# A change to a kernel

A Trainium2 kernel in raw Bass. Each change is traced through the code before it is run; then its result is given, and at the end why.

## The inputs

From the reference program:

~~~python
kernel_name = 'mk_vit_tower_cls_d2_tok_img256_r4_68784e'
~~~

The reference program's inputs, by name, type and shape:

~~~text
x: float32 [128, 1, 96, 96]
cls_tok: float32 [1, 1, 64]
L0_tok_W: float32 [7, 64]
L0_tok_b: float32 [64]
L0_attn_base_phases: float32 [2048, 64]
L0_attn_Wk1: float32 [64, 64]
L0_attn_bk1: float32 [64]
L0_attn_Wk2: float32 [64, 32]
L0_attn_bk2: float32 [32]
L0_attn_Wq1: float32 [64, 64]
L0_attn_bq1: float32 [64]
L0_attn_Wq2: float32 [64, 32]
L0_attn_bq2: float32 [32]
L0_attn_Wvc: float32 [64, 64]
L0_attn_bvc: float32 [64]
L0_attn_Wvp: float32 [64, 64]
L0_attn_bvp: float32 [64]
L0_attn_Wg1: float32 [64, 16]
L0_attn_bg1: float32 [16]
L0_attn_Wg2: float32 [16, 2]
L0_attn_bg2: float32 [2]
L0_attn_ln_g: float32 [64]
L0_attn_ln_b: float32 [64]
L0_attn_Wo: float32 [64, 64]
L0_attn_bo: float32 [64]
L0_ffn_Wg: float32 [8, 64]
L0_ffn_bg: float32 [8]
L0_ffn_W1: float32 [8, 256, 64]
L0_ffn_b1: float32 [8, 256]
L0_ffn_W2: float32 [8, 64, 256]
L0_ffn_b2: float32 [8, 64]
L1_attn_nu_log: float32 [64]
L1_attn_theta_log: float32 [64]
L1_attn_gamma_log: float32 [64]
L1_attn_B_re: float32 [64, 64]
L1_attn_B_im: float32 [64, 64]
L1_attn_C_re: float32 [64, 64]
L1_attn_C_im: float32 [64, 64]
L1_ffn_ln1_w: float32 [64]
L1_ffn_ln2_w: float32 [64]
L1_ffn_wq: float32 [64, 64]
L1_ffn_wk: float32 [32, 64]
L1_ffn_wv: float32 [32, 64]
L1_ffn_wo: float32 [64, 64]
L1_ffn_router_w: float32 [8, 64]
L1_ffn_w1: float32 [8, 170, 64]
L1_ffn_w2: float32 [8, 64, 170]
L1_ffn_w3: float32 [8, 170, 64]
~~~

## The kernel

This version passes the check below. Parts that the changes do not touch are left out, as marked.

~~~python
import numpy as np
import concourse.bass as bass
from concourse import mybir
from contextlib import ExitStack
F32 = mybir.dt.float32
F32R = mybir.dt.float32r
ALU = mybir.AluOpType
ACT = mybir.ActivationFunctionType
AX = mybir.AxisListType
B = 128
D = 64
L = 65
T = 5
NT = L // T
TOK = T * B
HALF = TOK // 2
E = 8
# ... lines 18 to 25 left out
def need(eng, sem, value):
    if not isinstance(value, int) or value > 0:
        eng.wait_ge(sem, value)
def take_waits(eng, taken):
    eng.sem_inc(taken, 1)
class Room:
# ... lines 32 to 34 left out
    def sb(self, name, shape, dt=F32):
        return self.ctx.enter_context(self.nc.sbuf_tensor(f"{self.phase}_{name}", shape, dt))
    def ps(self, name, rows, cols):
        banks = -(-cols // 512)
        return self.ctx.enter_context(self.nc.psum_tensor(f"{self.phase}_{name}", [rows, banks * 512], F32))
# ... lines 40 to 46 left out
class Chain:
# ... lines 48 to 57 left out
    def link(self, ins):
        ins.then_inc(self.sem, 1)
        self.k += 1
        self.eng.wait_ge(self.sem, self.i * self.per + (self.total + self.k))
# ... lines 62 to 67 left out
def norm_statistics(dve, chain, src, cen, sq, stats, rstd_asked, eps=EPS_LN):
    mean, var = stats[:, 0, :], stats[:, 1, :]
    chain.link(dve.tensor_reduce(mean, src, axis=AX.X, op=ALU.add))
# ... lines 71 to 73 left out
    chain.link(dve.tensor_reduce(var, sq, axis=AX.X, op=ALU.add))
    dve.tensor_scalar(var, var, 1.0 / D, eps, ALU.mult, ALU.add).then_inc(rstd_asked, 1)
# ... lines 76 to 78 left out
def products_unread(pe, psum, early, c, n, cols=512):
# ... lines 80 to 85 left out
def rstd_step(pool, stats, minus_half, rstd_asked, rstd_ready, n):
    pool.wait_ge(rstd_asked, n)
    pool.tensor_tensor(stats[:, 2, :], stats[:, 1, :], minus_half[:, 0:T], ALU.pow).then_inc(rstd_ready, 1)
# ... lines 89 to 110 left out
def tokenizer(nc, x, dram_early, dram_middle, dram_late, dram_turns, early, middle, late, turns_first, h,
              minus_half, nT, late_in):
    NR = 32
    QUADS = 4
    GROUP = QUADS * QUADS
    GROUPS = B // GROUP
    ec, _ = columns(EARLY)
    with ExitStack() as ctx:
        def sb(name, shape, dt=F32):
            return ctx.enter_context(nc.sbuf_tensor(name, shape, dt))
        def sem(name):
            return ctx.enter_context(nc.semaphore(name))
        images = [sb(f"images{n}", [IMG, GROUP, IMG]) for n in range(GROUPS)]
        filtered = [sb(f"filtered{k}", [128, QUADS, IMG]) for k in range(2)]
        Y = sb("rows_done", [IMG, NR, B])
        Z = sb("maps", [128, GRID * B])
        psF = [ctx.enter_context(nc.psum_tensor(f"ps_rows{k}", [128, 512], F32)) for k in range(2)]
        psT = [ctx.enter_context(nc.psum_tensor(f"ps_turned{k}", [IMG, QUADS, 128], F32)) for k in range(2)]
# ... lines 129 to 132 left out
        rows_mm, rows_out, turned, turned_out = (sem(n) for n in ("rows_mm", "rows_out", "turned", "turned_out"))
        cols_mm, cols_out, tok_mm, tok_out, cls_out, half_set, ones = (
            sem(n) for n in ("cols_mm", "cols_out", "tok_mm", "tok_out", "cls_out", "half_set", "ones"))
        first = slice(ec["rowsT"].start, ec["ident"].stop)
        rest = slice(ec["ident"].stop, None)
        with nc.Block() as block:
            @block.sync
            def _(sp):
                sp.dma_start(early[:, first], dram_early[:, first]).then_inc(rows_in, 16)
                for n in range(GROUPS):
                    sp.dma_start(images[n][:, :, :], x[:, n * GROUP:(n + 1) * GROUP, :]).then_inc(x_in[n], 16)
                sp.dma_start(early[:, rest], dram_early[:, rest]).then_inc(early_in, 16)
            @block.gpsimd
            def _(pool):
                pool.memset(minus_half[:, :], -0.5).then_inc(half_set, 1)
                pool.wait_ge(half_set, 1)
                pool.memset(nT[D:, :], 1.0).then_inc(ones, 1)
                pool.wait_ge(early_in, 16)
                pool.dma_start(middle[:, :], dram_middle).then_inc(late_in, 16)
                pool.dma_start(late[:, :], dram_late).then_inc(late_in, 16)
                pool.dma_start(turns_first[:, :, :], dram_turns[:, 0:T, :]).then_inc(late_in, 16)
            @block.tensor
            def _(pe):
# ... lines 156 to 163 left out
                def turn(n):
# ... lines 165 to 168 left out
                    last.then_inc(turned, 1)
# ... lines 170 to 191 left out
            def _(act):
                for n in range(GROUPS):
                    act.wait_ge(rows_mm, n + 1)
                    need(act, turned, n - 1)
# ... lines 196 to 201 left out
            def _(dve):
                for n in range(GROUPS):
                    dve.wait_ge(turned, n + 1)
                    into = Y[:, :, n * GROUP:(n + 1) * GROUP].rearrange("c r (q b) -> c r q b", q=QUADS)
                    dve.tensor_copy(into, psT[n % 2][:, :, :].rearrange("c b (q r) -> c r q b", r=NR)).then_inc(turned_out, 1)
# ... lines 207 to 214 left out
def pieces():
    return [(0, 512), (512, TOK - 512)]
HALF_B = B // 2
def attention0(nc, early, h, n_all, minus_half, nT, late_in, first):
    c, _ = columns(EARLY)
    with ExitStack() as ctx:
        sb = Room(nc, ctx, "attention0").sb
# ... lines 222 to 232 stand in the diff
        room = Room(nc, ctx, "project0")
        sb, ps = room.sb, room.ps
        cen, stats = [sb(f"cen{k}", [B, T, D]) for k in range(3)], [sb(f"stats{k}", [B, 3, T]) for k in range(3)]
        sq = sb("sq", [B, T, D])
        tanh1, tanh2 = [sb(f"tanh1{k}", [128, TOK]) for k in range(2)], [sb(f"tanh2{k}", [128, 2, HALF]) for k in range(2)]
        gate_w, gate_b, gate_p = sb("gate_w", [B, NG]), sb("gate_b", [B, 1]), sb("gate_p", [B, T, NG])
        first = sb("first", [1, 2])
# ... lines 240 to 242 left out
        (step, cen_set, sq_set, rstd_asked, rstd, n_set, T_mm, nT_set, A_mm, tanh1_set, B_mm, tanh2_set,
         phi_set, G_mm, gate_p_set, gate_set, gate_w_set, first_set, table) = room.sems(
            "step cen_set sq_set rstd_asked rstd n_set T_mm nT_set A_mm tanh1_set B_mm tanh2_set "
# ... lines 246 to 248 left out
        with nc.Block() as block:
            @block.gpsimd
            def _(pool):
                pool.memset(first[:, 0:1], 0.0).then_inc(first_set, 1)
                for g in range(NT):
                    rstd_step(pool, stats[g % 3], minus_half, rstd_asked, rstd, g + 1)
            @block.vector
            def _(dve):
                chain = Chain(dve, step)
                def centre(g):
                    mean = stats[g % 3][:, 0, :]
# ... lines 260 to 262 left out
                    dve.tensor_tensor(cen[g % 3][:, :, :], tile, over_width(mean), ALU.subtract).then_inc(cen_set, 1)
                def variance(g):
                    var = stats[g % 3][:, 1, :]
                    dve.wait_ge(sq_set, g + 1)
                    chain.link(dve.tensor_reduce(var, sq[:, :, :], axis=AX.X, op=ALU.add))
                    dve.tensor_scalar(var, var, 1.0 / D, EPS_LN, ALU.mult, ALU.add).then_inc(rstd_asked, 1)
                def normalise(g):
                    dve.wait_ge(rstd, g + 1)
                    dve.tensor_tensor(n_all[:, g * T:(g + 1) * T, :], cen[g % 3][:, :, :], over_width(stats[g % 3][:, 2, :]),
                                      ALU.mult).then_inc(n_set, 1)
                def gate(g):
# ... lines 274 to 278 left out
                    dve.tensor_reduce(gate_diff[:, g * T:(g + 1) * T], gate_p[:, :, :], axis=AX.X, op=ALU.add).then_inc(gate_set, 1)
# ... lines 280 to 285 left out
                dve.tensor_tensor(gate_w[:, :], wg2[:, 0:NG], wg2[:, NG:], ALU.subtract).then_inc(gate_w_set, 1)
                dve.tensor_tensor(gate_b[:, :], bg2[:, 0:1], bg2[:, 1:2], ALU.subtract).then_inc(gate_w_set, 1)
# ... lines 288 to 308 left out
                dve.tensor_scalar(gate_diff[:, :], gate_diff[:, :], gate_b[:, 0:1], None, ALU.add).then_inc(gate_set, 1)
            @block.scalar
            def _(act):
                def square(g):
                    act.wait_ge(cen_set, g + 1)
                    need(act, rstd_asked, g)
                    act.activation(sq[:, :, :], cen[g % 3][:, :, :], ACT.Square).then_inc(sq_set, 1)
                def keep_norm(g):
                    act.wait_ge(T_mm, g + 1)
                    act.copy(at(nT, g)[0:D, :], psT[:, 0:TOK]).then_inc(nT_set, 1)
# ... lines 319 to 329 left out
                act.activation(first[:, 1:2], first[:, 0:1], ACT.Tanh).then_inc(table, 1)
# ... lines 331 to 343 left out
            def _(pe):
# ... lines 345 to 363 left out
                def second_layer(g):
# ... lines 365 to 367 left out
                    for half in range(2):
                        for x in range(2):
                            rows = slice(D * x, D * x + D)
                            last = pe.matmul(psB[D * half:D * half + D, x, :], early[rows, c["wkq2"]][:, rows],
                                             hidden[rows, :, HALF_B * half:HALF_B * half + HALF_B], start=True, stop=True)
# ... lines 373 to 384 left out
def reduced_angle(dve, chain, ang, turns, quarter, half_pi):
    two_pi = (6.28125, 1.93500518798828125e-3, float(2 * np.pi - 6.28125 - 1.93500518798828125e-3))
    magic = 1.5 * 2 ** 23
    chain.link(dve.tensor_scalar(turns, ang, 1 / (2 * PI), quarter, ALU.mult, ALU.add))
    chain.link(dve.tensor_scalar(turns, turns, magic, None, ALU.add))
    chain.link(dve.tensor_scalar(turns, turns, magic, None, ALU.subtract))
    for part in two_pi:
# ... lines 392 to 398 stand in the diff
        sb, ps = room.sb, room.ps
        kf, qf = ([sb(f"{name}_feat{k}", [128, HB, L]) for k in range(2)] for name in ("key", "query"))
        nTb = sb("nT_batches", [128, BG, L])
        val, score = sb("values", [128, BG, D]), sb("scores", [128, BG, L])
        ang, turns = sb("ang", [128, L]), sb("turns", [128, L])
        cs_norm, th = sb("cs_norm", [128, L]), sb("gate_tanh", [B, L])
        psV, psS, psO = ps("psV", L, BG * D), ps("psS", L, 1024), [ps(f"psO{k}", 128, HB * L) for k in range(2)]
        psV = psV[:, :].rearrange("s (b d) -> s b d", d=D)
        psS = psS[:, :].rearrange("s (k n) -> s k n", k=2)
        (c_blank, c_step, c_feat, c_nTb, c_V, c_val, c_S, c_score, c_O, c_out, c_ang, c_cs, c_tanh, c_tab, moved_set, added, c_norm, c_diag) = room.sems(
            "blank step feat nTb V val S score O out ang cs tanh tab moved added norm diag")
        def group(x, i):
            return phi[:, x, :].rearrange("p (t b) -> p t b", b=HALF_B)[:, :, i * HB:(i + 1) * HB]
        with nc.Block() as block:
            @block.gpsimd
            def _(pool):
# ... lines 415 to 418 left out
                for g in range(NT):
                    need(pool, added, g)
                    tokens = slice(g * T, (g + 1) * T)
                    pool.tensor_tensor(n_all[:, tokens, :], n_all[:, tokens, :],
                                       early[:, c["bo0"]].unsqueeze(1).to_broadcast([B, T, D]), ALU.add).then_inc(moved_set, 1)
                    pool.wait_ge(moved_set, g + 1)
                    pool.tensor_tensor(h[:, tokens, :], h[:, tokens, :], n_all[:, tokens, :], ALU.add).then_inc(added, 1)
# ... lines 426 to 432 stand in the diff
            @block.scalar
            def _(act):
                act.activation(th[:, :], gate_diff[:, :], ACT.Tanh, scale=0.5).then_inc(c_tanh, 1)
                def features(i):
                    need(act, c_S, i - 1)
                    for x, dst in enumerate((kf, qf)):
                        act.activation(dst[i % 2][:, :, :].rearrange("p b t -> p t b"), group(x, i), ACT.Sin,
# ... lines 440 to 449 left out
                act.activation(cs[:, :], ang[:, :], ACT.Sin).then_inc(c_cs, 1)
# ... lines 451 to 455 left out
            def _(pe):
# ... lines 457 to 462 left out
                def scores(i):
                    pe.wait_ge(c_feat, i * 2 + 2)
                    need(pe, c_score, i * 2)
                    for j in range(HB):
                        for half in range(2):
                            rows = slice(D * half, D * half + D)
# ... lines 469 to 488 left out
                    scores(i + 1)
                outputs(NBG - 1)
            @block.vector
            def _(dve):
                chain = Chain(dve, c_step)
                def angles():
                    chain.link(dve.tensor_copy(ang[:, :], early[:, c["phase"]]))
# ... lines 496 to 501 stand in the diff
                    need(dve, c_V, i)
                    samples = nT[:, :].rearrange("p (t x b) -> p t x b", x=2, b=HALF_B)[:, :, :, i * HB:(i + 1) * HB]
                    dve.tensor_copy(nTb[:, :, :].rearrange("p (x b) t -> p t x b", x=2), samples).then_inc(c_nTb, 1)
                def weigh_scores(i):
                    dve.wait_ge(c_S, i + 1)
                    need(dve, c_O, i)
                    for k in range(2):
                        dve.tensor_tensor(score[0:L, k * HB:(k + 1) * HB, :],
                                          psS[:, k, 0:HB * L].rearrange("s (b t) -> s b t", t=L),
                                          early[0:L, c["causal0"]].unsqueeze(1).to_broadcast([L, HB, L]),
# ... lines 512 to 518 left out
                take_norm(1)
                dve.wait_ge(c_cs, 1)
                dve.tensor_tensor(cs_norm[:, :], cs[:, :], early[:, c["pos_norm"]], ALU.mult).then_inc(c_norm, 1)
                dve.wait_ge(c_blank, 2)
                for i in range(0, NBG - 2):
                    weigh_scores(i)
                    take_norm(i + 2)
                    keep_outputs(i)
# ... lines 527 to 533 stand in the diff
    with ExitStack() as ctx:
        room = Room(nc, ctx, "combine0")
# ... lines 536 to 542 stand in the diff
        next_cen, next_sq, next_n, next_stats = (sb("next_" + name, [B, n, D if n == T else T])
                                                 for name, n in (("cen", T), ("sq", T), ("n", T), ("stats", 3)))
        psP = ps("psP", 128, W * B)
# ... lines 546 to 560 stand in the diff
                pool.memset(halves[:, :], -0.5).then_inc(half_set, 1)
                pool.wait_ge(half_set, 1)
                for g, (t0, n) in enumerate(TILES):
                    pool.wait_ge(rstd_asked, g + 1)
                    pool.tensor_tensor(stats[g % 2][:, 2, 0:n], stats[g % 2][:, 1, 0:n], halves[:, 0:n], ALU.pow).then_inc(rstd, 1)
                pool.wait_ge(next_asked, 1)
                pool.tensor_tensor(next_stats[:, 2, :], next_stats[:, 1, :], halves[:, 0:T], ALU.pow).then_inc(next_rstd, 1)
                pool.wait_ge(late_in, 48)
            @block.vector
            def _(dve):
                chain = Chain(dve, step)
                def sums(g):
                    t0, n = TILES[g]
                    dve.wait_ge(P_mm, g + 1)
                    need(dve, Q_mm, g - 1)
                    before = z[(g - 1) % 2][:, TILES[g - 1][1] - 1, :] if g else None
                    for k in range(n):
                        values, turn = psP[:, k * B:(k + 1) * B], cs[:, t0 + k:t0 + k + 1]
                        if before is None:
                            ins = dve.tensor_scalar(z[g % 2][:, k, :], values, turn, None, ALU.mult)
                        else:
                            ins = dve.scalar_tensor_tensor(z[g % 2][:, k, :], values, turn, before, ALU.mult, ALU.add)
                        if k < n - 1:
                            chain.link(ins)
                        else:
                            ins.then_inc(z_set, 1)
                            dve.wait_ge(z_set, g + 1)
# ... lines 588 to 601 stand in the diff
                    dve.wait_ge(sq_set, g + 1)
                    chain.link(dve.tensor_reduce(var, sq[:, 0:n, :], axis=AX.X, op=ALU.add))
# ... lines 604 to 609 stand in the diff
                                      ALU.mult).then_inc(normed_set, 1)
                def residual(g):
                    t0, n = TILES[g]
                    dve.wait_ge(W_mm, g + 1)
                    dve.tensor_tensor(h[:, t0:t0 + n, :], h[:, t0:t0 + n, :], psW[0][:, 0:n, :], ALU.add).then_inc(added, 1)
                def centre_next():
                    mean, tile = next_stats[:, 0, :], h[:, 0:T, :]
                    dve.wait_ge(added, 2)
                    chain.link(dve.tensor_reduce(mean, tile, axis=AX.X, op=ALU.add))
                    chain.link(dve.tensor_scalar(mean, mean, 1.0 / D, None, ALU.mult))
                    dve.tensor_tensor(next_cen[:, :, :], tile, over(mean, T), ALU.subtract).then_inc(next_centred, 1)
                def variance_next():
                    var = next_stats[:, 1, :]
                    dve.wait_ge(next_squared, 1)
                    chain.link(dve.tensor_reduce(var, next_sq[:, :, :], axis=AX.X, op=ALU.add))
                    dve.tensor_scalar(var, var, 1.0 / D, EPS_LN, ALU.mult, ALU.add).then_inc(next_asked, 1)
                def normalise_next():
                    dve.wait_ge(next_rstd, 1)
                    dve.tensor_tensor(next_n[:, :, :], next_cen[:, :, :], over(next_stats[:, 2, :], T), ALU.mult).then_inc(next_set, 1)
                def low_next():
                    dve.wait_ge(next_hi, 1)
# ... lines 631 to 669 stand in the diff
                    need(act, W_mm, g - 1)
                    rows, pairs = (slice(0, D), 1) if n == 1 else (slice(0, 128), n // 2)
                    act.activation(normedT[g % 2][rows, 0:pairs, :].rearrange("p k b -> p (k b)"), psN[rows, 0:pairs * B],
                                   ACT.Identity, bias=early[rows, c["lnb"]], scale=early[rows, c["lng"]]).then_inc(NT_set, 1)
                def square(g):
                    n = TILES[g][1]
                    act.wait_ge(cen_set, g + 1)
                    need(act, rstd_asked, g)
                    act.activation(sq[:, 0:n, :], cen[g % 2][:, 0:n, :], ACT.Square).then_inc(sq_set, 1)
                contents(0)
                positions(0)
                for g in range(N + 2):
                    if g + 1 < N:
                        contents(g + 1)
                    if 2 <= g:
                        turned(g - 2)
                    if g < N:
                        square(g)
                    if g + 1 < N:
                        positions(g + 1)
                    if g == N:
# ... lines 691 to 693 left out
                act.copy(first[:, :, 0:D].bitcast(F32R), next_n[:, :, :]).then_inc(next_hi, 1)
            @block.tensor
            def _(pe):
                def position_values(g):
                    t0, n = TILES[g]
                    need(pe, z_set, g)
                    for begin in range(0, n * B, 512):
                        m = min(512, n * B - begin)
                        last = pe.matmul(psP[:, begin:begin + m], early[:, c["wvp"]],
                                         nT[:, t0 * B + begin:t0 * B + begin + m], start=True, stop=True)
                    last.then_inc(P_mm, 1)
                def contents(g):
                    t0, n = TILES[g]
                    need(pe, con_set, g)
                    for k in range(n):
# ... lines 709 to 720 stand in the diff
                def turn(g):
                    n = TILES[g][1]
                    pe.wait_ge(normed_set, g + 1)
                    need(pe, NT_set, g)
                    if n == 1:
                        last = pe.transpose(psN[0:D, 0:B], normed[g % 2][:, 0, :], ident)
                    else:
                        for k in range(n // 2):
                            last = pe.transpose(psN[:, k * B:(k + 1) * B],
                                                normed[g % 2][:, 2 * k:2 * k + 2, :].rearrange("b t d -> b (t d)"), ident)
                    last.then_inc(N_mm, 1)
                def projection(g):
                    n = TILES[g][1]
# ... lines 734 to 761 left out
def top_two(dve, chain, val, room, descend, big):
    eq, ranked, left, best, first, second, m1, m2 = room
    for at, (values, place, top) in enumerate(((val, first, m1), (left, second, m2))):
        over = lambda x: x.unsqueeze(2).to_broadcast([B, T, E])
        yield from chain.spread(dve.tensor_reduce(top, values, axis=AX.X, op=ALU.max))
        yield from chain.spread(dve.tensor_tensor(eq, values, over(top), ALU.is_equal))
        yield from chain.spread(dve.tensor_tensor(ranked, eq, descend, ALU.mult))
        yield from chain.spread(dve.tensor_reduce(best, ranked, axis=AX.X, op=ALU.max))
# ... lines 770 to 773 left out
def over_bodies(body, chain=None, per=0):
# ... lines 775 to 780 left out
def moe(nc, layer, late, early, src, resid, out, minus_half, first, shares, ahead=None):
# ... lines 782 to 784 left out
    PAIRS = E // 2
# ... lines 786 to 828 left out
    with ExitStack() as ctx:
        room = Room(nc, ctx, f"moe{layer}")
        sb, ps = room.sb, room.ps
# ... lines 832 to 835 left out
        cen, sq, stats = sb("cen", [B, T, D]), sb("sq", [B, T, D]), sb("stats", [B, 3, T])
# ... lines 837 to 859 left out
        if ahead:
# ... lines 861 to 863 left out
            psO, psI, W = psU[3], psY_both, 2 * D
            lc = columns(LATE)[0]
            powers = early[:, ec["descend"]][:, E - T:E]
        ident = early[:, ec["ident"]]
        TURNS = [(0, T)] if layer == 0 else [(0, 4), (4, T)]
# ... lines 869 to 874 left out
        def turned_ps(t, last):
            if layer == 1 and last and t == T - 1:
                return psU[2][:, 0:2 * D]
            t0 = max(t0 for t0, _ in TURNS if t0 <= t)
# ... lines 879 to 905 left out
        with nc.Block() as block:
            @block.gpsimd
            def _(pool):
# ... lines 909 to 911 left out
                def add_pairs(j):
                    need(pool, out_mm, j * PARTS)
                    for p in (1, 2, 3):
                        pool.wait_ge(weighed, j * PAIRS + (p + 1))
                        need(pool, summed, (j * SUMS + (p - 1)) if p > 1 else 0)
                        for half in range(2):
                            cols = slice(half * HALF, half * HALF + HALF)
                            into, before = y_sum[:, cols], (y_sum if p > 1 else y[:, 0, :])[:, cols]
                            ins = pool.tensor_tensor(into, before, y[:, p, cols], ALU.add)
# ... lines 921 to 932 left out
                if ahead:
                    pool.memset(ahead.into[0:D, 2 * W:], 0.0).then_inc(zeros, 1)
# ... lines 935 to 937 left out
                pool.sem_inc(rstd, 1)
# ... lines 939 to 948 left out
                if layer == 1:
                    add_first(NT - 1)
                    pool.sem_inc(half_added, 1)
            @block.sync
            def _(sp):
# ... lines 954 to 956 left out
                for g in range(NT):
# ... lines 958 to 964 left out
                    for p in range(PAIRS):
                        need(sp, weighed, (g - 1) * PAIRS + (p + 1) if g else 0)
                        for side in range(2):
                            sp.dma_start(share[64 * side:64 * side + 64, p, :].rearrange("d (t b) -> d t b", b=B),
                                         shares[g % 2][:, 2 * p + side, :].unsqueeze(0).to_broadcast([64, T, B])).then_inc(share_in[p], 16)
# ... lines 970 to 974 left out
            def _(act):
# ... lines 976 to 987 left out
                def keep_transposed(g, part):
                    t0, t1 = TURNS[part]
                    act.wait_ge(T_mm, g * PARTS + (part + 1))
                    take_waits(act, act_taken)
                    act.copy(nTr[g % 2][:, t0 * B:t1 * B], psM[:, 0:(t1 - t0) * B]).then_inc(nTr_set, 1)
# ... lines 993 to 998 left out
                def read_out(j, part, last=False):
                    t0, t1 = TURNS[part]
# ... lines 1001 to 1097 left out
            def _(dve):
                chain = Chain(dve, step)
                def norm(g):
                    past, into = (0, nrm) if g < NT else (NT, ahead.n_tile[g - NT])
                    tile = src[:, bass.ds((g - past) * T, T), :]
                    mean, var = stats[:, 0, :], stats[:, 1, :]
# ... lines 1104 to 1126 left out
                def over(x):
                    return x.unsqueeze(2).to_broadcast([B, T, E])
# ... lines 1129 to 1180 left out
                        yield from chain.spread(dve.tensor_tensor(S["first"], S["first"], over(V["rec"]), ALU.mult))
                        yield from chain.spread(dve.tensor_tensor(S["second"], S["second"], over(V["w2"]), ALU.mult))
                        dve.tensor_tensor(dst, S["first"], S["second"], ALU.add).then_inc(routed, 1)
# ... lines 1184 to 1186 left out
                        yield from chain.spread(dve.tensor_tensor(S["first"], S["ranked"], over(V["best"]), ALU.is_equal))
# ... lines 1188 to 1193 left out
                        yield from chain.spread(dve.tensor_tensor(S["first"], S["first"], S["second"], ALU.add))
# ... lines 1195 to 1199 left out
                        yield from chain.spread(dve.tensor_tensor(S["first"], S["first"], S["val"], ALU.mult))
# ... lines 1201 to 1203 left out
                        dve.tensor_tensor(dst, S["first"], over(V["rec"]), ALU.mult).then_inc(routed, 1)
                    yield
                    dve.wait_ge(routed, g + 1)
                def weigh(j, p, last=False):
# ... lines 1208 to 1214 left out
                    for psum, cols in turns:
                        into, by = y[:, p, cols], share[:, p, cols]
                        if len(turns) == 1:
                            into, by = (x.rearrange("d (x n) -> d x n", x=2) for x in (into, by))
                        if layer == 0:
                            ins = dve.scalar_tensor_tensor(into, psum, late[:, c["b2"]][:, p:p + 1], by, ALU.add, ALU.mult)
                        else:
                            ins = dve.tensor_tensor(into, psum, by, ALU.mult)
# ... lines 1223 to 1233 left out
                def last_outputs(j):
# ... lines 1235 to 1239 left out
                    turned = [(0, 4, psM[:, 0:8 * D]), (4, T, psU[2][:, 0:2 * D])] if layer == 1 else [(0, T, psM[:, 0:2 * T * D])]
                    for side in range(2):
                        for t0, t1, psum in turned:
                            tile = resid[:, j * T + t0:j * T + t1, :]
                            ins = dve.tensor_tensor(tile, tile, psum.rearrange("b (t x d) -> b t x d", x=2, d=D)[:, :, side, :], ALU.add)
# ... lines 1245 to 1304 left out
            def _(pe):
                def transposes(g, part):
                    t0, t1 = TURNS[part]
# ... lines 1308 to 1345 left out
                def down(j, p, last=False):
# ... lines 1347 to 1355 left out
                    psum = outputs_ps(p, last)
# ... lines 1357 to 1360 left out
                def turn_out(j, part, last=False):
                    t0, t1 = (0, T) if last else TURNS[part]
# ... lines 1363 to 1433 left out
class RecurrenceAhead:
    def __init__(self, sb, w):
        W = 2 * D
# ... lines 1437 to 1442 left out
        self.into, self.through = sb("ahead_into", [128, 3 * W]), sb("ahead_through", [128, T * D])
        self.last_through = sb("ahead_last_through", [128, D])
        self.n_tile = [sb(f"ahead_n_tile{k}", [B, T, D]) for k in range(2)]
def recurrence(nc, early, h, x, minus_half, ahead, n_next):
    ec, _ = columns(EARLY)
    W, AHEAD = 2 * D, len(ahead.n_tile)
    with ExitStack() as ctx:
        room = Room(nc, ctx, "recur")
        sb, ps = room.sb, room.ps
        lam, out_w, into, through, last_through, n_tile = (
            ahead.lam, ahead.out_w, ahead.into, ahead.through, ahead.last_through, ahead.n_tile)
        nT = [sb(f"nT{k}", [128, 3, B]) for k in range(2)]
        cen, stats = [sb(f"cen{k}", [B, T, D]) for k in range(3)], [sb(f"stats{k}", [B, 3, T]) for k in range(3)]
        sq = sb("sq", [B, T, D])
# ... lines 1457 to 1464 left out
        ident = early[:, ec["ident"]]
        with nc.Block() as block:
# ... lines 1467 to 1539 left out
            def _(dve):
                chain = Chain(dve, step)
                def centre(g):
                    mean = stats[g % 3][:, 0, :]
# ... lines 1544 to 1547 left out
                def variance(g):
                    var = stats[g % 3][:, 1, :]
                    dve.wait_ge(sq_set, g + 1 - AHEAD)
                    chain.link(dve.tensor_reduce(var, sq[:, :, :], axis=AX.X, op=ALU.add))
                    dve.tensor_scalar(var, var, 1.0 / D, EPS_LN, ALU.mult, ALU.add).then_inc(rstd_asked, 1)
                def normalise(g):
                    dve.wait_ge(rstd, g + 1 - AHEAD)
                    need(dve, T_mm, g - 1)
                    dve.tensor_tensor(n_tile[g % 2][:, :, :], cen[g % 3][:, :, :], over_width(stats[g % 3][:, 2, :]),
                                      ALU.mult).then_inc(n_set, 1)
# ... lines 1558 to 1563 left out
                def centre_next():
                    mean, tile = next_stats[:, 0, :], h[:, 0:T, :]
# ... lines 1566 to 1599 left out
def attention1(nc, late, early, turns_d, turns_first, h, x, minus_half, first):
    with ExitStack() as ctx:
        sb = Room(nc, ctx, "attention1").sb
        nT, qx, kx = sb("nT", [128, L * B]), sb("queries", [128, L * B]), sb("keys", [128, L * B])
# ... lines 1604 to 1608 left out
def project1(nc, late, early, turns_d, turns_first, h, x, minus_half, nT, qx, kx, sides, made, n_first):
    c, ec = columns(LATE)[0], columns(EARLY)[0]
    with ExitStack() as ctx:
        room = Room(nc, ctx, "project1")
        sb, ps = room.sb, room.ps
        cen, stats = [sb(f"cen{k}", [B, T, D]) for k in range(3)], [sb(f"stats{k}", [B, 5, T]) for k in range(3)]
        sq, halves = sb("sq", [B, T, D]), sb("halves", [B, 2 * T])
# ... lines 1616 to 1618 left out
        psT, psQ, psK = ps("psT", 128, TOK), ps("psQ", 128, TOK), ps("psK", 128, TOK)
# ... lines 1620 to 1627 left out
        with nc.Block() as block:
# ... lines 1629 to 1656 left out
                pool.tensor_copy(made.unit[:, :], early[:, ec["ident"]][:, 0:L - 1]).then_inc(made_set, 1)
                pool.wait_ge(made_set, 6)
            @block.vector
            def _(dve):
                chain = Chain(dve, step)
                def centre(g):
                    mean = stats[g % 3][:, 0, :]
# ... lines 1664 to 1667 left out
                def variance(g):
                    total, var, both = stats[g % 3][:, 0, :], stats[g % 3][:, 1, :], stats[g % 3][:, 2, :]
                    dve.wait_ge(sq_set, g)
                    chain.link(dve.tensor_reduce(total, sq[:, :, :], axis=AX.X, op=ALU.add))
                    dve.tensor_scalar(var, total, 1.0 / D, EPS_LN, ALU.mult, ALU.add).then_inc(factors_asked, 1)
                    dve.tensor_scalar(both, total, (1.0 + EPS_RMS) / D, EPS_LN * EPS_RMS, ALU.mult, ALU.add).then_inc(factors_asked, 1)
                def normalise(g):
                    dve.wait_ge(factors, g)
                    need(dve, T_mm, g - 1)
                    twice_over(dve, n_tile[g % 2], cen[g % 3], stats[g % 3][:, 4, :]).then_inc(n_set, 1)
                    dve.tensor_tensor(x[:, g * T:(g + 1) * T, :], cen[g % 3][:, :, :], over_width(stats[g % 3][:, 3, :]),
                                      ALU.mult).then_inc(x_set, 1)
# ... lines 1680 to 1737 left out
                        last = pe.transpose(psT[:, t * B:(t + 1) * B], n_tile[g % 2][:, t, :], early[:, ec["ident"]])
# ... lines 1739 to 1771 left out
def heads1(nc, late, early, nT, qx, kx, sides, made):
# ... lines 1773 to 1775 left out
    QUAD = 4
# ... lines 1777 to 1779 left out
    with ExitStack() as ctx:
        room = Room(nc, ctx, "heads1")
        sb, ps = room.sb, room.ps
# ... lines 1783 to 1797 left out
        with nc.Block() as block:
            @block.gpsimd
            def _(pool):
                def keys(i):
                    need(pool, S_mm, (i - 1) * PER)
                    for hd in range(NH):
                        rows = slice(32 * hd, 32 * hd + 32)
# ... lines 1805 to 1867 left out
            def _(dve):
                for hd in (0, 1):
                    rows = slice(32 * hd, 32 * hd + 32)
# ... lines 1871 to 1884 left out
                def normalise(q):
                    dve.wait_ge(exp_set, q + 1)
                    dve.tensor_reduce(total[q % 2][:, :], prob[q % 3][:, :, :], axis=AX.X, op=ALU.add).then_inc(total_set, 1)
                    dve.wait_ge(total_set, q + 1)
                    dve.reciprocal(inv[q % 2][:, :], total[q % 2][:, :]).then_inc(inv_set, 1)
                    dve.wait_ge(inv_set, q + 1)
                    dve.tensor_tensor(prob[q % 3][:, :, :], prob[q % 3][:, :, :], over_keys(inv[q % 2][:, :]),
                                      ALU.mult).then_inc(prob_set, 1)
# ... lines 1893 to 1898 left out
            def _(act):
# ... lines 1900 to 1912 left out
                def keep_outputs(q):
                    act.wait_ge(O_mm, q + 1)
                    into = nT[:, :].rearrange("p (t b) -> p b t", b=B)[:, q * QUAD:(q + 1) * QUAD, 1:]
                    act.copy(into, psO[:, 0:QUAD * TQ].rearrange("p (b t) -> p b t", t=TQ)).then_inc(y_set, 1)
                for hd in (2, 3):
                    rows = slice(32 * hd, 32 * hd + 32)
# ... lines 1919 to 1932 left out
def output1(nc, late, early, h, x, yT, minus_half, first):
    c, ec = columns(LATE)[0], columns(EARLY)[0]
    PAIRS = [(2 * k, 2 if 2 * k + 1 < NT else 1) for k in range((NT + 1) // 2)]
    NPAIR = len(PAIRS)
    with ExitStack() as ctx:
# ... lines 1938 to 1943 left out
        ident = early[:, ec["ident"]]
        with nc.Block() as block:
            @block.tensor
            def _(pe):
# ... lines 1948 to 1956 left out
                def turn(k):
                    rows = D * PAIRS[k][1]
# ... lines 1959 to 1971 left out
            def _(act):
                for k in range(NPAIR):
                    rows = D * PAIRS[k][1]
# ... lines 1975 to 1984 left out
            def _(dve):
                for k, (g, n) in enumerate(PAIRS):
                    tile = x[:, g * T:(g + n) * T, :].rearrange("b (s t) d -> b t s d", t=T)
                    turned = psB[k % 2][:, 0:T * 128].rearrange("b (t s d) -> b t s d", s=2, d=D)[:, :, 0:n, :]
# ... lines 1989 to 2005 left out
def program(nc, x, early_d, middle_d, late_d, turns_d, out, phases=99):
    with ExitStack() as ctx:
        def sb(name, shape, dt=F32):
            return ctx.enter_context(nc.sbuf_tensor(name, shape, dt))
        early = sb("early", [128, columns(EARLY)[1]])
        late = sb("late", [128, columns(LATE)[1]])
        h = sb("h", [B, L, D])
        n_all = sb("n_all", [B, L, D])
        minus_half = sb("minus_half", [B, T])
        turns_first = sb("turns_first", [128, T, D])
        late_in = ctx.enter_context(nc.semaphore("late_in"))
        shares = nc.dram_tensor("shares", (2, T, E, B), F32, kind="Internal").ap()
        with nc.sbuf_tensor("first_tile", [B, T, 2 * D], F32) as first:
            with ExitStack() as both:
                ahead = RecurrenceAhead(lambda name, shape: both.enter_context(nc.sbuf_tensor(name, shape, F32)), late)
                with nc.sbuf_tensor("middle", [128, columns(MIDDLE)[1]], F32) as middle:
                    with nc.sbuf_tensor("attention0_nT", [128, L * B], F32) as nT:
# ... lines 2023 to 2049 left out
    rows = np.concatenate([m2 @ lo2 @ lo1, m2 @ hi2 @ lo1, m1 @ lo1, m1 @ hi1])
# ... lines 2051 to 2091 left out
    over = lambda v, n=128: np.broadcast_to(row(v), (n, np.size(v)))
# ... lines 2093 to 2141 left out
        rest = slice(REST1 * (e % 3), REST1 * (e % 3 + 1))
# ... lines 2143 to 2162 left out
~~~

## The check

Each version is built for the chip and then run in the instruction-level simulator with its race detector on. The run must end, and the outputs must be finite and agree with the reference within bounds. A version can fail by a data race, a semaphore race, a deadlock, NaN or inf, wrong values, a read of memory that it has not written, or a refusal by the build. The simulator fills memory that was never written with NaN and refuses most reads of bytes that still belong to an earlier tile. The race detector takes semaphore waits and drains, with what follows from them, as order. Queue order serves between TensorE's matmuls and transposes, except in the row-tile case below; on another engine it does not order a compute instruction's write after an earlier compute instruction's read, whatever the distance. It also counts as data races, when nothing orders them, two engines on one PSUM bank and 32-partition quadrant, reads included; two matmuls from different row tiles of one tiling mode into one bank and quadrant; and two Pool instructions in which different Q7 cores both read or both write the same 16 partitions, the cores being counted from each operand's start partition. A wait on an engine's compute instruction covers its earlier compute instructions. Most reads of SBUF or PSUM bytes last written under another tensor's name are refused, padding included.

## Change 1, to the kernel above

~~~diff
--- before.py
+++ after.py
@@ -222,11 +222,12 @@
         phi = sb("phi", [128, 2, L * HALF_B])
         gate_diff = sb("gate_diff", [B, L])
         gates = sb("gates", [B, 2, L])
+        centre = sb("centre", [128, D])
         cs = sb("cs", [128, L])
         cs_diag = sb("cs_diag", [128, L, D])
         project0(nc, early, c, h, n_all, minus_half, nT, phi, gate_diff)
-        content0(nc, early, c, h, n_all, nT, phi, gate_diff, gates, cs, cs_diag)
-        combine0(nc, early, c, h, nT, phi, gates, cs, cs_diag, late_in, first)
+        content0(nc, early, c, h, n_all, nT, phi, gate_diff, gates, cs, cs_diag, centre)
+        combine0(nc, early, c, h, nT, phi, gates, cs, cs_diag, centre, late_in, first)
 def project0(nc, early, c, h, n_all, minus_half, nT, phi, gate_diff):
     NG = 16
     with ExitStack() as ctx:
@@ -392,7 +393,7 @@
         chain.link(dve.scalar_tensor_tensor(ang, turns, -part, ang, ALU.mult, ALU.add))
     chain.link(dve.tensor_scalar(ang, ang, half_pi, PI_BELOW, ALU.add, ALU.min))
     chain.link(dve.tensor_scalar(ang, ang, -PI_BELOW, None, ALU.max))
-def content0(nc, early, c, h, n_all, nT, phi, gate_diff, gates, cs, cs_diag):
+def content0(nc, early, c, h, n_all, nT, phi, gate_diff, gates, cs, cs_diag, centre):
     HB = BG // 2
     with ExitStack() as ctx:
         room = Room(nc, ctx, "content0")
@@ -426,7 +427,7 @@
                     need(pool, c_norm, 1 if g == 2 else 0)
                     for k in ([g - 2] if 2 <= g < NT - 1 else range(NT - 3, NT) if g == NT - 1 else []):
                         turned = slice(k * T, (k + 1) * T)
-                        pool.tensor_tensor(cs_diag[:, turned, :], early[:, c["stack2"]].unsqueeze(1).to_broadcast([128, T, D]),
+                        pool.tensor_tensor(cs_diag[:, turned, :], centre[:, :].unsqueeze(1).to_broadcast([128, T, D]),
                                            cs_norm[:, turned].unsqueeze(2).to_broadcast([128, T, D]), ALU.mult).then_inc(c_diag, 1)
                 pool.wait_ge(added, NT)
                 pool.wait_ge(c_diag, NT)
@@ -496,6 +497,7 @@
                     reduced_angle(dve, chain, ang[:, :], turns[:, :], early[:, c["quarter"]], early[:, c["half_pi"]])
                     dve.sem_inc(c_ang, 1)
                     dve.wait_ge(c_tanh, 1)
+                    chain.link(dve.tensor_scalar(centre[:, :], early[:, c["stack2"]], -1.0 / D, None, ALU.add))
                     dve.tensor_scalar(gates[:, 0, :], th[:, :], 0.5, 0.5, ALU.mult, ALU.add).then_inc(c_tab, 1)
                     dve.tensor_scalar(gates[:, 1, :], th[:, :], -0.5, 0.5, ALU.mult, ALU.add).then_inc(c_tab, 1)
                 def take_norm(i):
@@ -527,7 +529,7 @@
                 for i in (NBG - 2, NBG - 1):
                     weigh_scores(i)
                     keep_outputs(i)
-def combine0(nc, early, c, h, nT, phi, gates, cs, cs_diag, late_in, first):
+def combine0(nc, early, c, h, nT, phi, gates, cs, cs_diag, centre, late_in, first):
     W = 8
     TILES = [(0, 1)] + [(1 + W * k, W) for k in range((L - 1) // W)]
     N = len(TILES)
@@ -536,7 +538,7 @@
         sb, ps = room.sb, room.ps
         z = [sb(f"running{k}", [128, W, B]) for k in range(2)]
         con, pos = [sb(f"content_t{k}", [B, W, D]) for k in range(2)], [sb(f"position_t{k}", [B, W, D]) for k in range(2)]
-        mix, sq, normed = sb("mix", [B, W, D]), sb("sq", [B, W, D]), [sb(f"normed{k}", [B, W, D]) for k in range(2)]
+        sq, normed = sb("sq", [B, W, D]), [sb(f"normed{k}", [B, W, D]) for k in range(2)]
         cen, stats = [sb(f"cen{k}", [B, W, D]) for k in range(2)], [sb(f"stats{k}", [B, 3, W]) for k in range(2)]
         normedT = [sb(f"normedT{k}", [128, W // 2, B]) for k in range(2)]
         halves = sb("halves", [B, W])
@@ -546,15 +548,17 @@
         psC, psQ, psW = ([ps(f"{name}{k}", B, W * D) for k in range(n)] for name, n in (("psC", 1), ("psQ", 2), ("psW", 1)))
         psN = ps("psN", 128, W // 2 * B)
         psX = ps("psX", 128, 512)
-        UNREAD, UNREAD_END = {0: 2, 1: 2, 2: 2, 3: 1}, {N - 2: 1, N - 1: 2}
+        UNREAD, UNREAD_END = {0: 2, 1: 1}, {N - 2: 1, N - 1: 2}
         psC, psQ, psW = ([x[:, :].rearrange("b (t d) -> b t d", d=D) for x in y] for y in (psC, psQ, psW))
-        (step, half_set, P_mm, z_set, Q_mm, C_mm, con_set, pos_set, mix_set, cen_set, sq_set, rstd_asked, rstd, normed_set,
+        (step, half_set, P_mm, z_set, Q_mm, C_mm, con_set, pos_set, cen_set, sq_set, rstd_asked, rstd, normed_set,
          N_mm, NT_set, W_mm, added, next_centred, next_squared, next_asked, next_rstd, next_set, next_hi, next_lo) = room.sems(
-            "step half_set P_mm z_set Q_mm C_mm con_set pos_set mix_set cen_set sq_set rstd_asked rstd normed_set "
+            "step half_set P_mm z_set Q_mm C_mm con_set pos_set cen_set sq_set rstd_asked rstd normed_set "
             "N_mm NT_set W_mm added next_centred next_squared next_asked next_rstd next_set next_hi next_lo")
         ident = early[:, c["ident"]]
         def over(x, n):
             return x[:, 0:n].unsqueeze(2).to_broadcast([B, n, D])
+        def fused(n):
+            return 3 if n == W else 0
         with nc.Block() as block:
             @block.gpsimd
             def _(pool):
@@ -588,14 +592,14 @@
                         before = z[g % 2][:, k, :]
                 def mixing(g):
                     t0, n = TILES[g]
-                    mean = stats[g % 2][:, 0, :]
+                    dve.wait_ge(con_set, g + 1)
+                    dve.wait_ge(Q_mm, g + 1)
+                    for k in range(fused(n)):
+                        dve.scalar_tensor_tensor(cen[g % 2][:, k, :], psQ[g % 2][:, k, :], gates[:, 0, t0 + k:t0 + k + 1],
+                                                 con[g % 2][:, k, :], ALU.mult, ALU.add)
                     dve.wait_ge(pos_set, g + 1)
-                    dve.wait_ge(con_set, g + 1)
-                    chain.link(dve.tensor_tensor(mix[:, 0:n, :], pos[g % 2][:, 0:n, :], con[g % 2][:, 0:n, :], ALU.add))
-                    dve.sem_inc(mix_set, 1)
-                    chain.link(dve.tensor_reduce(mean[:, 0:n], mix[:, 0:n, :], axis=AX.X, op=ALU.add))
-                    chain.link(dve.tensor_scalar(mean[:, 0:n], mean[:, 0:n], 1.0 / D, None, ALU.mult))
-                    dve.tensor_tensor(cen[g % 2][:, 0:n, :], mix[:, 0:n, :], over(mean, n), ALU.subtract).then_inc(cen_set, 1)
+                    rest = slice(fused(n), n)
+                    dve.tensor_tensor(cen[g % 2][:, rest, :], pos[g % 2][:, rest, :], con[g % 2][:, rest, :], ALU.add).then_inc(cen_set, 1)
                 def variance(g):
                     n = TILES[g][1]
                     var = stats[g % 2][:, 1, 0:n]
@@ -604,6 +608,7 @@
                     dve.tensor_scalar(var, var, 1.0 / D, EPS_LN, ALU.mult, ALU.add).then_inc(rstd_asked, 1)
                 def normalise(g):
                     n = TILES[g][1]
+                    dve.wait_ge(cen_set, g + 1)
                     dve.wait_ge(rstd, g + 1)
                     need(dve, N_mm, g - 1)
                     dve.tensor_tensor(normed[g % 2][:, 0:n, :], cen[g % 2][:, 0:n, :], over(stats[g % 2][:, 2, :], n),
@@ -631,39 +636,39 @@
                     dve.tensor_tensor(first[:, :, D:], next_n[:, :, :], first[:, :, 0:D], ALU.subtract).then_inc(next_lo, 1)
                 sums(0)
                 for g in range(N + 3):
+                    if 1 <= g <= N:
+                        variance(g - 1)
                     if g + 1 < N:
                         sums(g + 1)
-                    if 1 <= g <= N:
-                        variance(g - 1)
                     if g < N:
                         mixing(g)
+                    if 1 <= g <= N:
+                        normalise(g - 1)
                     if g == N + 2:
                         normalise_next()
                     if 3 <= g:
                         residual(g - 3)
                     if g == N:
                         centre_next()
-                    if 1 <= g <= N:
-                        normalise(g - 1)
                     if g == N + 1:
                         variance_next()
                 low_next()
             @block.scalar
             def _(act):
-                def gated(g, psum, side, into, done):
+                def gated(g, psum, side, into, done, k0=0):
                     t0, n = TILES[g]
-                    for k in range(n):
+                    for k in range(k0, n):
                         ins = act.activation(into[g % 2][:, k, :], psum[:, k, :], ACT.Copy,
                                              scale=gates[:, side, t0 + k:t0 + k + 1])
                     ins.then_inc(done, 1)
                 def contents(g):
                     act.wait_ge(C_mm, g + 1)
-                    need(act, mix_set, g - 1)
+                    need(act, cen_set, g - 1)
                     gated(g, psC[0], 1, con, con_set)
                 def positions(g):
                     act.wait_ge(Q_mm, g + 1)
-                    need(act, mix_set, g - 1)
-                    gated(g, psQ[g % 2], 0, pos, pos_set)
+                    need(act, cen_set, g - 1)
+                    gated(g, psQ[g % 2], 0, pos, pos_set, fused(TILES[g][1]))
                 def turned(g):
                     n = TILES[g][1]
                     act.wait_ge(N_mm, g + 1)
@@ -709,12 +714,13 @@
                         for half in range(2):
                             rows = slice(D * half, D * half + D)
                             last = pe.matmul(psC[0][rows, k, :], phi[rows, 0, (t0 + k) * HALF_B:(t0 + k + 1) * HALF_B],
-                                             ident[rows, rows], start=True, stop=True)
+                                             centre[rows, :], start=True, stop=True)
                     last.then_inc(C_mm, 1)
                 def positions(g):
                     t0, n = TILES[g]
                     pe.wait_ge(z_set, g + 1)
                     need(pe, pos_set, g - 1)
+                    need(pe, cen_set, g - 1)
                     for k in range(n):
                         last = pe.matmul(psQ[g % 2][:, k, :], z[g % 2][:, k, :], cs_diag[:, t0 + k, :], start=True, stop=True)
                     last.then_inc(Q_mm, 1)
~~~

### Trace

1. The diff in order.
- `attention0`: new SBUF tensor `centre` [128, D], passed to `content0` and `combine0`.
- `content0`, Pool: `cs_diag` is built from `centre` instead of `early[:, c["stack2"]]`.
- `content0`, DVE: one linked `tensor_scalar` writes `centre`.
- `combine0` allocation: `mix` and `mix_set` go, `UNREAD` shrinks, `fused(n)` is 3 for n = 8 and 0 for n = 1.
- DVE `mixing`: three `scalar_tensor_tensor` read `psQ[g % 2]` and write `cen`; the rest adds `pos` and `con`; the mean steps go.
- `normalise` gains a wait on `cen_set`; the DVE loop is reordered.
- ACT: `contents` and `positions` wait on `cen_set`; `positions` starts at k0 = 3.
- PE: `contents` multiplies by `centre[rows, :]`; `positions` also waits on `cen_set`.

2. Is `centre` written before its readers? DVE issues `chain.link(dve.tensor_scalar(centre[:, :], ...))`, and `link` waits for its completion. Later the same engine issues the `cs_norm` product with `.then_inc(c_norm, 1)`. Pool reads first at g = 2, after `need(pool, c_norm, 1 if g == 2 else 0)`. That wait covers the earlier `centre` write. The PE reads belong to the next block. The name is live in both rooms, and it costs 256 bytes per partition while `mix` returns 2048 in `combine0`. The operand is SBUF fp32 on DVE and Pool, and as a moving operand of 64 rows for `psC`. This closes.

3. Do the values agree? Taking `stack2` as two stacked identities, as its use with `cs_diag` implies, row p of `centre` is the unit vector minus 1/64. `phi[rows].T @ centre[rows, :]` gives each row minus its mean over D. For the positions, the sum over 128 rows of u_p(unit − 1/64) is the folded vector minus its own mean. The gates are scalars per sample and token, so gating and adding keep a zero mean. Hence `pos + con` is already centred and the removed mean is redundant. Rounding differs only at fp32 scale. The contents of `stack2` are in a left-out part.

4. `mixing`, operands. `scalar_tensor_tensor` takes `psQ` (PSUM), a [B,1] pointer `gates` (SBUF) and `con` (SBUF). Only one tensor input is in PSUM, as the Trainium skill's PSUM page demands. For g = 0, `fused(1)` is 0, `rest` is 0:1 and no PSUM read occurs. For g = 1, slices 0..2 are fused and 3..7 come from `pos`. ACT writes exactly `range(3, 8)`, so nothing unwritten is read.

5. WAR on `cen`. Tile 3 writes `cen[1]`, last read by `normalise(1)` in DVE trip 2 and by `square(1)`. In trip 3 `variance(2)` comes first, and its `chain.link` waits on a later DVE instruction, which covers `normalise(1)`. The earlier `variance(1)` waited on `sq_set` 2, covering `square(1)`. Both are ordered.

6. `con` and `pos` reuse. `contents(3)` writes `con[1]` after `need(act, cen_set, 2)`, which covers the reads of tile 1: the `.then_inc(cen_set, 1)` sits on the last instruction of `mixing`, later than the fused ones. `positions(3)` writes `pos[1]` under the same value. Clean.

7. `psQ` reuse by PE. `positions(3)` writes `psQ[1]` after `need(pe, pos_set, 2)` (ACT finished tile 1) and `need(pe, cen_set, 2)` (DVE finished tile 1). Ordered against both readers.

8. Deadlock? DVE trip 1: `variance(0)` waits for `sq_set` 1, and ACT `square(0)` needs only `cen_set` 1 from trip 0. Then `sums(2)` needs `P_mm` 3 and `Q_mm` 1, and `mixing(1)` needs `con_set` 2, `Q_mm` 2, `pos_set` 2. ACT reaches `positions(1)` in its trip 0 after `square(0)`, needing `Q_mm` 2, which needs `z_set` 2 from `sums(1)` in DVE trip 0. In trip 2 of ACT, `turned(0)` needs `N_mm` 1 from `normalise(0)` of DVE trip 1. No cycle appears in these lines. PE's main loop and `products_unread` are left out.

9. Do DVE and ACT meet on a `psQ` bank? `psQ{k}` has W * D = 8 × 64 = 512 fp32 columns, so `ps` gives it one whole 2 KiB bank, over 128 partitions. For g = 1 both engines use `psQ[1]`:
- ACT `positions(1)`: waits `Q_mm` 2, then five activations read `psum[:, 3..7, :]`, ending with `pos_set` 2.
- DVE `mixing(1)`: waits `con_set` 2 and `Q_mm` 2, then three reads of `psQ[1][:, 0..2, :]`.

`dve.wait_ge(pos_set, g + 1)` stands after the fused loop, so it does not put these reads behind ACT's.

10. Might another edge order them? `con_set` 2 comes from `contents(1)`, issued on ACT before `positions(1)`; it says nothing of the later activations. `sq_set` 1, waited on by `variance(0)`, comes from `square(0)`, also before `positions(1)`. `sums(2)` needs `P_mm` and `Q_mm` 1, neither derived from `pos_set` 2. In the other direction ACT's `positions(1)` needs `need(act, cen_set, 0)`, which is no wait, and `square(0)` waited only for `cen_set` 1, before `mixing(1)`. So neither side waits for the other. The middle trip g = 4 is the same: ACT waits `Q_mm` 5 and `cen_set` 3, DVE waits `con_set` 5 and `Q_mm` 5. The last tile, g = 8, repeats it.

11. Do the disjoint columns save it? No. The Trainium skill's PSUM page says two engines on one bank and quadrant collide, a ScalarE read against a VectorE read included, even at disjoint columns. The check counts the same pairing as a data race, and both operands span all four quadrants.

12. Weighing. Synchronised reuse, the algebra and `centre`'s readiness hold in the printed lines. The unordered reads of one `psQ` bank by VectorE and ScalarE occur on each of the eight wide tiles, both released by the same `Q_mm` value. The forecast is a data race of the PSUM bank kind, first at tile 1 of `combine0`.

Verdict before the run: it fails with a data race (chance of passing: 5 in 100).

### Result

The version failed with a data race.

~~~text
PsumBankConflict: PSUM bank conflict (core 0): DVE READ(combine0_psQ1) and the earlier Activation READ(combine0_psQ1) both use PSUM bank 4, partitions 0-31, and nothing orders them: the earlier instruction is Activation instruction #142 and engine DVE is only synchronized with Activation instructions through #137.
Prior Instruction I-2238 : ACT Activation out=[dt.float32@combine0_position_t1_set+448:[[512, 128], [1, 64]]] in=[dt.float32@combine0_psQ1_set+448:[[512, 128], [1, 64]], 0, dt.float32@attention0_gates_set+8:[[130, 128], [1, 1]], 0] func=ActivationFunctionType.Copy  update:S[combine0_pos_set]++1
Current Instruction I-1956 : DVE TensorScalarPtr wait:S[combine0_Q_mm]>=2 out=[dt.float32@combine0_cen1_set:[[512, 128], [1, 64]]] in=[dt.float32@combine0_psQ1_set:[[512, 128], [1, 64]], dt.float32@attention0_gates_set+1:[[130, 128], [1, 1]], dt.float32@combine0_content_t1_set:[[512, 128], [1, 64]]] op0=AluOpType.mult reverse0=False op1=AluOpType.add reverse1=False apply_transpose=False is_tensor_scalar_addr=False is_scalar_tensor_tensor=True is_tensor_tensor_scan=False negate_second_output=False 
~~~

## Trying a fix

Steps 9 and 10 found this fault. Activation #142, reading combine0_psQ1 at +448, is slice 7 of positions(1); the DVE read is slice 0 of mixing(1), released by Q_mm>=2. Synchronisation through #137 matches square(0). Waiting for pos_set before the fused loop supplies the missing order.

~~~diff
--- before.py
+++ after.py
@@ -595,8 +595,8 @@
                     dve.wait_ge(con_set, g + 1)
                     dve.wait_ge(Q_mm, g + 1)
+                    dve.wait_ge(pos_set, g + 1)
                     for k in range(fused(n)):
                         dve.scalar_tensor_tensor(cen[g % 2][:, k, :], psQ[g % 2][:, k, :], gates[:, 0, t0 + k:t0 + k + 1],
                                                  con[g % 2][:, k, :], ALU.mult, ALU.add)
-                    dve.wait_ge(pos_set, g + 1)
                     rest = slice(fused(n), n)
                     dve.tensor_tensor(cen[g % 2][:, rest, :], pos[g % 2][:, rest, :], con[g % 2][:, rest, :], ALU.add).then_inc(cen_set, 1)
~~~

pos_set g + 1 follows the last ACT read of psQ[g % 2], and PE reuses that bank only after cen_set, so every pair is ordered. positions(g) needs no result of mixing(g), so moving the wait adds no cycle. No count or space changes. What remains is a fault hidden behind the first, in the reordered loop, the left-out PE loop or the contents of stack2; the printed lines suggest none. Chance of passing: 88 in 100.

The patched version passed the check.

The pass confirms that waiting for `pos_set` before the fused loop orders the two readers of `psQ` and builds no deadlock; the patched version was not run on a chip. The patch cures the fault and keeps the fused reads. It gives up their overlap with `positions(g)`. The kept `Q_mm` wait is redundant. A new semaphore after the fused reads, waited on by ACT before `positions(g)`, could order them the other way.

## Why change 1 failed

The rule is in the check and in the Trainium skill's PSUM page: two engines on one bank and 32-partition quadrant collide, two reads and disjoint columns included. Before the change, `mixing` read `pos` and `con` in SBUF, and only ACT read `psQ`. The page reports `PSUM_COLLISION` and mostly wrong data for overlapping ScalarE and VectorE reads, so a chip's result can be wrong too; this kernel was not run there.

The trace in hindsight. The forecast was right, by the right cause. Steps 9 and 10 decided it, and step 11 supplied the rule for disjoint columns; all three hold. Step 3 rested on the assumed contents of `stack2`, and step 8 left PE's main loop and `products_unread` open. The pass of the patched version, with the same centred operand and the same loops, settles both doubts for this check.

To carry over. When a change makes a second engine access a PSUM bank and 32-partition quadrant that another engine also accesses, reads included, check that a wait puts one engine's accesses after the completion of the other's, in either direction. Two readers that both wait on the matmul's semaphore are not ordered by it, and disjoint columns do not help.
